# Two residual graph layers over a dense adjacency, each with layer norm

A Trainium2 kernel in raw Bass, and a series of changes to it. Each change is traced through the code, then its result is given.

The kernel keeps the features in SBUF with nodes on the partitions and streams 1024 by 1024 blocks of the adjacency through `raw`, four units to a block; `B` numbers the blocks through three phases. The scalar engine rounds each unit into `hi`, the vector engine puts the remainder into `lo`, and the tensor engine accumulates the products in `main[par]` and `side[par]`. Phases 1 and 2 form the first layer, with the lower triangle of its second product done in phase 1's dual blocks; phase 3 forms the second layer. The epilogue of a finished chunk, numbered `m`, runs as hooks inside the next chunk's blocks (the last one after all blocks): the sums are copied to `turn`, transposed back into `main[par]`, and scaled or normalised by the vector engine. Counting semaphores order everything, chiefly `hi_ready`, `lo_ready`, `unit_done`, `turn_ready`, `turned`, `released` and `normed`.

## The reference

~~~python
import numpy as np
import jax
import jax.numpy as jnp
def _softmax(x, axis=-1):
    return jax.nn.softmax(x, axis=axis)
def _gelu(x):
    return jax.nn.gelu(x, approximate=True)
def _silu(x):
    return jax.nn.silu(x)
def _sigmoid(x):
    return jax.nn.sigmoid(x)
def _layernorm(x, axis=-1, eps=1e-5):
    m = jnp.mean(x, axis=axis, keepdims=True)
    v = jnp.var(x, axis=axis, keepdims=True)
    return (x - m) / jnp.sqrt(v + eps)
def _scatter_add(tgt, idx, src, axis=0):
    return tgt.at[idx].add(src)
def _segment_sum(src, seg, n):
    return jax.ops.segment_sum(src, seg, n)
kernel_name = 'mk_adj_resnorm_d2_adj_128_ea44a4'
def setup_inputs(seed: int = 0):
    np.random.seed(seed)
    _w = jnp.asarray
    def _rec_inputs():
        import jax
        import jax.numpy as jnp
        _gk = jax.random.key(seed)
        x = -0.000929 + 1 * jax.random.normal(jax.random.fold_in(_gk, 1), (8192, 128), jnp.float32)
        _w = (1.0 + jnp.arange(8192, dtype=jnp.float32)) ** -0.5
        _w = _w / _w.mean()
        _pij = jnp.clip(0.000976562 * _w[:, None] * _w[None, :], 0.0, 1.0)
        _a = jax.random.uniform(jax.random.fold_in(_gk, 2), (8192, 8192)) < _pij
        _a = jnp.logical_or(_a, jnp.swapaxes(_a, -1, -2))
        _a = jnp.logical_or(_a, jnp.eye(8192, dtype=bool))
        _af = _a.astype(jnp.float32)
        _af = _af * jax.random.uniform(jax.random.fold_in(_gk, 3), (8192, 8192), jnp.float32, 0.05, 5.41998)
        adj = _af
        return x, adj
    x, adj = _rec_inputs()
    def _L0_gnn_setup():
        import jax, jax.numpy as jnp
        import numpy as np
        IN_F, OUT_F = (128, 128)
        R, LEV, N = (2, 2, 8192)
        JD = (R - 1) * LEV + 1
        key = jax.random.key(seed)
        ks = jax.random.split(key, 7)
        x = jax.random.normal(ks[0], (N, IN_F), dtype=jnp.float32)
        d_list = jax.random.uniform(ks[1], (JD, N), dtype=jnp.float32)
        U = jax.random.normal(ks[2], (N, N), dtype=jnp.float32)
        Vt = jax.random.normal(ks[3], (N, N), dtype=jnp.float32)
        bound = float(np.sqrt(6.0 / (IN_F + OUT_F)))
        weight = jax.random.uniform(ks[4], (IN_F, OUT_F), dtype=jnp.float32, minval=-bound, maxval=bound)
        filt = jax.random.uniform(ks[5], (JD, N), dtype=jnp.float32, minval=0.9, maxval=1.1)
        bias = jnp.zeros((OUT_F,), dtype=jnp.float32)
        return {'x': x, 'd_list': d_list, 'U': U, 'Vt': Vt, 'weight': weight, 'filt': filt, 'bias': bias}
    _L0_gnn_all = _L0_gnn_setup()
    _L0_gnn_in = {k: v for k, v in _L0_gnn_all.items() if k in ('d_list', 'weight', 'filt', 'bias', )}
    del _L0_gnn_all
    def _L1_gnn_setup():
        import jax, jax.numpy as jnp
        import numpy as np
        N, E, D = (8192, 8192, 128)
        key = jax.random.key(seed)
        k1, k2 = jax.random.split(key)
        X = jax.random.normal(k1, (N, D), dtype=jnp.float32)
        H = jax.random.uniform(k2, (N, E), dtype=jnp.float32)
        return {'X': X, 'H': H}
    _L1_gnn_all = _L1_gnn_setup()
    _L1_gnn_in = {k: v for k, v in _L1_gnn_all.items() if k in ()}
    del _L1_gnn_all
    return {
        "x": x,
        "adj": adj,
        "L0_gnn_d_list": _L0_gnn_in["d_list"],
        "L0_gnn_weight": _L0_gnn_in["weight"],
        "L0_gnn_filt": _L0_gnn_in["filt"],
        "L0_gnn_bias": _L0_gnn_in["bias"],
    }
def reference(x, adj, L0_gnn_d_list, L0_gnn_weight, L0_gnn_filt, L0_gnn_bias):
    import jax
    import jax.numpy as jnp
    def _L0_gnn_ref(x, d_list, U, Vt, weight, filt, bias):
        import jax, jax.numpy as jnp
        import numpy as np
        IN_F, OUT_F = (128, 128)
        R, LEV, N = (2, 2, 8192)
        JD = (R - 1) * LEV + 1
        xw = x @ weight
        Vxw = Vt @ xw
        scale = jnp.sum(d_list * filt * d_list, axis=0)
        out = U @ (scale[:, None] * Vxw)
        return out + bias
    def _L1_gnn_ref(X, H):
        import jax, jax.numpy as jnp
        import numpy as np
        N, E, D = (8192, 8192, 128)
        msg = jnp.matmul(H.T, X)
        inv_deg = 1.0 / H.sum(axis=0)
        inv_deg = jnp.where(jnp.isinf(inv_deg), 0.0, inv_deg)
        return msg * inv_deg[:, None]
    x = _layernorm(x + _L0_gnn_ref(x, L0_gnn_d_list, adj, adj, L0_gnn_weight, L0_gnn_filt, L0_gnn_bias), axis=-1)
    x = _layernorm(x + _L1_gnn_ref(x, adj), axis=-1)
    return x
_drawn_inputs = setup_inputs
def setup_inputs(seed=0):
    import zlib
    import numpy as np
    out = dict(_drawn_inputs(seed))
    spreads = {'L0_gnn_bias': (0.0, 0.1)}
    factors = {}
    for name, (base, spread) in spreads.items():
        noise = np.random.default_rng([zlib.crc32(name.encode()), seed]).standard_normal(out[name].shape)
        drawn = base * np.exp(spread * noise) if base else spread * noise
        out[name] = jnp.asarray(drawn.astype(out[name].dtype))
    for name, factor in factors.items():
        out[name] = (out[name] * factor).astype(out[name].dtype)
    return out
~~~

## The kernel

This version passes the check below.

~~~python
from contextlib import ExitStack
import concourse.bass as bass
from concourse import mybir
F32 = mybir.dt.float32
F32R = mybir.dt.float32r
BF16 = mybir.dt.bfloat16
U32 = mybir.dt.uint32
ALU = mybir.AluOpType
ACT = mybir.ActivationFunctionType
AX = mybir.AxisListType
P = 128
CHUNK = 1024
BANK = 512
HALVES = CHUNK // BANK
TILES = CHUNK // P
PAIR = 2
UNITS = TILES // PAIR
UNIT = PAIR * CHUNK
LO_RING = 2
EPS = 1e-5
LARGEST_WITHOUT_INVERSE = 2.0 ** -128
def build(nc, x, xT, A, AT, d, filt, weight, bias, out):
    N = x.shape[0]
    NC = N // CHUNK
    T = N // P
    NR = d.shape[1]
    assert NC % 2 == 0 and NC >= 4
    A_units = A.rearrange("(j u two p) i -> j u p two i", u=UNITS, two=PAIR, p=P)
    AT_units = AT.rearrange("(j u two p) i -> j u p two i", u=UNITS, two=PAIR, p=P)
    x_chunks = x.rearrange("(c t p) f -> c p t f", t=TILES, p=P)
    out_chunks = out.rearrange("(c t p) f -> c p t f", t=TILES, p=P)
    def first_block(phase, I):
        if phase == 1:
            return NC * I
        if phase == 2:
            return NC * NC + NC * I - I * (I - 1) // 2
        return NC * NC + NC * (NC + 1) // 2 + NC * I
    with ExitStack() as ctx:
        def sb(name, shape, dt=F32):
            return ctx.enter_context(nc.sbuf_tensor(name, shape, dt))
        def sem(name):
            return ctx.enter_context(nc.semaphore(name))
        features = sb("features", [P, 2, N])
        partial = sb("partial", [P, N])
        raw = sb("raw", [P, UNITS, UNIT])
        hi = sb("hi", [P, UNITS, UNIT], F32R)
        lo = sb("lo", [P, LO_RING, UNIT], F32R)
        HB = TILES // 2 * P
        w_hi = sb("w_hi", [P, 2, 2, HB], F32R)
        w_lo = sb("w_lo", [P, 2, 2, HB], F32R)
        turn = sb("turn", [P, CHUNK])
        rows = sb("rows", [P, TILES, P])
        deg_parts = sb("deg_parts", [P, NC, T])
        inv_deg = sb("inv_deg", [P, T])
        no_inv = sb("no_inv", [P, T], U32)
        zero_col = sb("zero_col", [P, T])
        ones = sb("ones", [P, T])
        abs_deg = sb("abs_deg", [P, T])
        d_sb = sb("d_sb", [P, NR, T])
        filt_sb = sb("filt_sb", [P, NR, T])
        scale = sb("scale", [P, T])
        w_sb = sb("w_sb", [P, P])
        bias_sb = sb("bias_sb", [P, 1])
        ident = sb("ident", [P, P])
        zeros = sb("zeros", [P, BANK], BF16)
        stats = sb("stats", [P, TILES, 6])
        mean = sb("mean", [P, TILES])
        spread = sb("spread", [P, TILES])
        var = sb("var", [P, TILES])
        eps_sb = sb("eps_sb", [P, 1])
        std = sb("std", [P, TILES])
        rstd = sb("rstd", [P, TILES])
        newton = sb("newton", [P, TILES])
        main = [ctx.enter_context(nc.psum_tensor(f"main{p}", [P, HALVES, BANK], F32)) for p in range(2)]
        side = [ctx.enter_context(nc.psum_tensor(f"side{p}", [P, HALVES, BANK], F32)) for p in range(2)]
        xt_loaded = [sem(f"xt_loaded{c}") for c in range(NC)]
        small_loaded = sem("small_loaded")
        w_loaded = sem("w_loaded")
        consts_ready = sem("consts_ready")
        xw_summed = sem("xw_summed")
        xw_ready = sem("xw_ready")
        side_zeroed = sem("side_zeroed")
        scale_step = sem("scale_step")
        raw_loaded = [sem(f"raw_loaded{u}") for u in range(UNITS)]
        hi_ready = sem("hi_ready")
        lo_ready = sem("lo_ready")
        unit_done = sem("unit_done")
        w_hi_ready = sem("w_hi_ready")
        w_lo_ready = sem("w_lo_ready")
        turn_ready = sem("turn_ready")
        turned = sem("turned")
        released = sem("released")
        x_loaded = sem("x_loaded")
        norm_step = sem("norm_step")
        var_ready = sem("var_ready")
        std_ready = sem("std_ready")
        normed = sem("normed")
        deg_step = sem("deg_step")
        stored = sem("stored")
        block = ctx.enter_context(nc.Block())
        def walk(eng, work, epilogue):
            def chunk1(I, par):
                first, _ = epilogue(1, I - 1, I - 1, 1 - par)
                work(1, I, I, NC * I, par, False, first)
                if not (isinstance(I, int) and I == NC - 1):
                    with eng.Fori(I + 1, NC) as J:
                        work(1, I, J, (NC - 1) * I + J, par, False, {})
                with eng.Fori(0, I) as J:
                    work(1, I, J, (NC - 1) * I + NC + J, par, True, {})
            work(1, 0, 0, 0, 0, False, {})
            with eng.Fori(1, NC) as J:
                work(1, 0, J, J, 0, False, {})
            with eng.Fori(0, NC // 2 - 1) as q:
                chunk1(2 * q + 1, 1)
                chunk1(2 * q + 2, 0)
            chunk1(NC - 1, 1)
            for I in range(NC):
                B = first_block(2, I)
                kind, chunk = (2, I - 1) if I else (1, NC - 1)
                first, second = epilogue(kind, chunk, NC + I - 1, (I + 1) % 2)
                work(2, I, I, B, I % 2, False, first)
                if I + 1 < NC:
                    work(2, I, I + 1, B + 1, I % 2, False, second)
                else:
                    for hook in second.values():
                        hook()
                if I + 2 < NC:
                    with eng.Fori(I + 2, NC) as J:
                        work(2, I, J, B - I + J, I % 2, False, {})
            def chunk3(I, par, kind):
                B = first_block(3, I)
                first, second = epilogue(kind, I - 1 if kind == 3 else NC - 1, 2 * NC + I - 1, 1 - par)
                work(3, I, 0, B, par, False, first)
                work(3, I, 1, B + 1, par, False, second)
                with eng.Fori(2, NC) as J:
                    work(3, I, J, B + J, par, False, {})
            chunk3(0, 0, 2)
            with eng.Fori(0, NC // 2 - 1) as q:
                chunk3(2 * q + 1, 1, 3)
                chunk3(2 * q + 2, 0, 3)
            chunk3(NC - 1, 1, 3)
            first, second = epilogue(3, NC - 1, 3 * NC - 1, 1)
            for hook in (*first.values(), *second.values()):
                hook()
        def is_first(B):
            return isinstance(B, int) and B == 0
        def operands(phase, dual):
            return slice(0, 2) if dual else slice(1, 2) if phase == 2 else slice(0, 1)
        @block.sync
        def _(sp):
            sp.dma_start(w_sb[:, :], weight).then_inc(w_loaded, 16)
            for c in range(NC):
                sp.dma_start(partial[:, c * CHUNK:(c + 1) * CHUNK],
                             xT[:, c * CHUNK:(c + 1) * CHUNK]).then_inc(xt_loaded[c], 16)
            def load(phase, I, J, B, par, dual, hooks):
                units = A_units if phase == 3 else AT_units
                for u in range(UNITS):
                    if not is_first(B):
                        sp.wait_ge(lo_ready, UNITS * B - UNITS + u + 1)
                    sp.dma_start(raw[:, u, :].rearrange("p (two i) -> p two i", two=PAIR),
                                 units[J, u, :, :, bass.ds(I * CHUNK, CHUNK)]).then_inc(raw_loaded[u], 16)
            walk(sp, load, lambda kind, chunk, m, par: ({}, {}))
        @block.gpsimd
        def _(pool):
            pool.memset(ident[:, :], 0.0).then_inc(consts_ready, 1)
            pool.wait_ge(consts_ready, 1)
            pool.affine_select(out=ident[:, :], in_=ident[:, :], compare_op=ALU.not_equal, fill=1.0,
                               base=0, pattern=[[-1, P]], channel_multiplier=1).then_inc(consts_ready, 1)
            pool.memset(zeros[:, :], 0.0).then_inc(consts_ready, 1)
            pool.memset(eps_sb[:, :], EPS).then_inc(consts_ready, 1)
            pool.memset(zero_col[:, :], 0.0).then_inc(consts_ready, 1)
            pool.memset(ones[:, :], 1.0).then_inc(consts_ready, 1)
            pool.dma_start(d_sb[:, :, :], d).then_inc(small_loaded, 16)
            pool.dma_start(filt_sb[:, :, :], filt).then_inc(small_loaded, 16)
            pool.dma_start(bias_sb[:, :], bias).then_inc(small_loaded, 16)
            with pool.Fori(0, NC) as c:
                pool.wait_ge(normed, c)
                pool.dma_start(rows[:, :, :], x_chunks[c]).then_inc(x_loaded, 16)
            with pool.Fori(0, NC) as c:
                pool.wait_ge(normed, c + NC + 1)
                pool.dma_start(out_chunks[c], rows[:, :, :]).then_inc(stored, 16)
            pool.wait_ge(stored, 16 * NC)
        @block.scalar
        def _(act):
            def split_features(phase, J, B, dual, half):
                ops = operands(phase, dual)
                if not is_first(B):
                    act.wait_ge(unit_done, UNITS * B - UNITS + 2 * half + 2)
                if dual:
                    act.wait_ge(released, J + 1)
                elif phase == 1:
                    act.wait_ge(xw_ready, NC)
                elif phase == 2:
                    act.wait_ge(released, J + 1)
                else:
                    act.wait_ge(normed, J + 1)
                act.activation(w_hi[:, half, ops, :],
                               features[:, ops, bass.ds(J * CHUNK + half * HB, HB)], ACT.Copy).then_inc(w_hi_ready, 1)
            def split(phase, I, J, B, par, dual, hooks):
                for u in range(UNITS):
                    act.wait_ge(raw_loaded[u], 16 * B + 16)
                    if not is_first(B):
                        act.wait_ge(unit_done, UNITS * B - UNITS + u + 1)
                    if phase == 1:
                        for k in range(PAIR):
                            part = slice(k * CHUNK, (k + 1) * CHUNK)
                            at = bass.ds(J * TILES + PAIR * u + k, 1)
                            done = act.activation(hi[:, u, part], raw[:, u, part], ACT.Copy,
                                                  accum_out=deg_parts[:, I, at])
                        done.then_inc(hi_ready, 1)
                    else:
                        act.activation(hi[:, u, :], raw[:, u, :], ACT.Copy).then_inc(hi_ready, 1)
                    if u % 2 == 0:
                        split_features(phase, J, B, dual, u // 2)
                    if u in hooks:
                        hooks[u]()
            def epilogue(kind, chunk, m, par):
                def copy_out():
                    if kind == 1:
                        act.wait_ge(unit_done, UNITS * NC * (m + 1))
                    else:
                        act.wait_ge(unit_done, UNITS * first_block(3, m - 2 * NC + 1))
                    act.wait_ge(turned, m)
                    if kind == 1:
                        act.activation(partial[:, bass.ds(chunk * CHUNK, CHUNK)],
                                       side[par][:, :, :].rearrange("p h n -> p (h n)"), ACT.Copy)
                    act.activation(turn[:, :], main[par][:, :, :].rearrange("p h n -> p (h n)"),
                                   ACT.Copy).then_inc(turn_ready, 1)
                def deviation():
                    act.wait_ge(var_ready, m - NC + 1)
                    act.activation(std[:, :], var[:, :], ACT.Sqrt, bias=eps_sb[:, :]).then_inc(std_ready, 1)
                if kind == 1:
                    return {3: copy_out}, {}
                if kind == 2:
                    return {}, {2: deviation}
                return {3: copy_out}, {2: deviation}
            act.wait_ge(consts_ready, 6)
            for c in range(NC):
                act.wait_ge(xw_summed, c + 1)
                banks = (main[1], side[1])[c % 2]
                act.activation(features[:, 0, c * CHUNK:(c + 1) * CHUNK],
                               banks[:, :, :].rearrange("p h n -> p (h n)"), ACT.Copy).then_inc(xw_ready, 1)
            act.wait_ge(side_zeroed, 1)
            walk(act, split, epilogue)
        @block.vector
        def _(dve):
            def split_features(phase, J, B, dual, half):
                ops = operands(phase, dual)
                dve.wait_ge(w_hi_ready, 2 * B + half + 1)
                dve.tensor_tensor(w_lo[:, half, ops, :],
                                  features[:, ops, bass.ds(J * CHUNK + half * HB, HB)],
                                  w_hi[:, half, ops, :].bitcast(F32), ALU.subtract).then_inc(w_lo_ready, 1)
            def split(phase, I, J, B, par, dual, hooks):
                for u in range(UNITS):
                    if u % 2 == 0:
                        split_features(phase, J, B, dual, u // 2)
                    dve.wait_ge(hi_ready, UNITS * B + u + 1)
                    if not (is_first(B) and u < LO_RING):
                        dve.wait_ge(unit_done, UNITS * B + u + 1 - LO_RING)
                    dve.tensor_tensor(lo[:, u % LO_RING, :], raw[:, u, :], hi[:, u, :].bitcast(F32),
                                      ALU.subtract).then_inc(lo_ready, 1)
                    if u in hooks:
                        hooks[u]()
            def invert_degrees():
                deg = inv_deg[:, :]
                dve.tensor_reduce(deg, deg_parts[:, :, :].rearrange("p c t -> p t c"), AX.X,
                                  ALU.add).then_inc(deg_step, 1)
                dve.wait_ge(deg_step, 1)
                dve.scalar_tensor_tensor(out=abs_deg[:, :], in0=deg, scalar=-1.0, in1=deg, op0=ALU.mult,
                                         op1=ALU.max).then_inc(deg_step, 1)
                dve.wait_ge(deg_step, 2)
                dve.tensor_scalar(no_inv[:, :], abs_deg[:, :], LARGEST_WITHOUT_INVERSE, None,
                                  ALU.is_le).then_inc(deg_step, 1)
                dve.wait_ge(deg_step, 3)
                dve.copy_predicated(deg, no_inv[:, :], ones[:, :]).then_inc(deg_step, 1)
                dve.wait_ge(deg_step, 4)
                dve.reciprocal(inv_deg[:, :], deg).then_inc(deg_step, 1)
                dve.wait_ge(deg_step, 5)
                dve.copy_predicated(inv_deg[:, :], no_inv[:, :], zero_col[:, :]).then_inc(deg_step, 1)
                dve.wait_ge(deg_step, 6)
            norm_steps = 9
            def epilogue(kind, chunk, m, par):
                turned_rows = main[par][:, :, :].rearrange("p h (t f) -> p (h t) f", f=P)
                tiles = bass.ds(chunk * TILES, TILES)
                columns = bass.ds(chunk * CHUNK, CHUNK)
                def per_row(column):
                    return column[:, tiles].unsqueeze(2).to_broadcast([P, TILES, P])
                def scale_rows():
                    dve.wait_ge(turned, m + 1)
                    dve.tensor_tensor(features[:, 1, columns].rearrange("p (t f) -> p t f", f=P),
                                      turned_rows, per_row(scale), ALU.mult).then_inc(released, 1)
                def add_parts():
                    dve.wait_ge(unit_done, UNITS * first_block(2, chunk + 1))
                    dve.wait_ge(turned, m)
                    dve.scalar_tensor_tensor(out=turn[:, :], in0=main[par][:, :, :].rearrange("p h n -> p (h n)"),
                                             scalar=bias_sb[:, 0:1], in1=partial[:, columns],
                                             op0=ALU.add, op1=ALU.add).then_inc(turn_ready, 1)
                def moments_of_rows():
                    step = norm_steps * (m - NC)
                    dve.wait_ge(turned, m + 1)
                    if kind == 2:
                        dve.wait_ge(x_loaded, 16 * (chunk + 1))
                        dve.tensor_tensor(rows[:, :, :], turned_rows, rows[:, :, :], ALU.add)\
                           .then_inc(released, 1)
                    else:
                        if not (isinstance(chunk, int) and chunk == 0):
                            dve.wait_ge(stored, 16 * chunk)
                        dve.tensor_tensor(rows[:, :, :], turned_rows, per_row(inv_deg), ALU.mult)\
                           .then_inc(released, 1)
                    dve.wait_ge(released, m + 1)
                    if kind == 3:
                        dve.tensor_tensor(rows[:, :, :], rows[:, :, :],
                                          features[:, 0, columns].rearrange("p (t f) -> p t f", f=P),
                                          ALU.add).then_inc(norm_step, 1)
                    else:
                        dve.sem_inc(norm_step, 1)
                    dve.wait_ge(norm_step, step + 1)
                    for t in range(TILES):
                        done = dve.bn_stats(stats[:, t, :], rows[:, t, :])
                    done.then_inc(norm_step, 1)
                    dve.wait_ge(norm_step, step + 2)
                    even, odd = stats[:, :, 0:3], stats[:, :, 3:6]
                    dve.tensor_tensor(mean[:, :], even[:, :, 1], odd[:, :, 1], ALU.add)
                    dve.tensor_tensor(spread[:, :], even[:, :, 1], odd[:, :, 1], ALU.subtract)
                    dve.tensor_tensor(var[:, :], even[:, :, 2], odd[:, :, 2], ALU.add).then_inc(norm_step, 1)
                    dve.wait_ge(norm_step, step + 3)
                    dve.tensor_scalar(mean[:, :], mean[:, :], 0.5, None, ALU.mult)
                    dve.scalar_tensor_tensor(out=spread[:, :], in0=spread[:, :], scalar=0.25, in1=spread[:, :],
                                             op0=ALU.mult, op1=ALU.mult).then_inc(norm_step, 1)
                    dve.wait_ge(norm_step, step + 4)
                    dve.scalar_tensor_tensor(out=var[:, :], in0=var[:, :], scalar=1.0 / P, in1=spread[:, :],
                                             op0=ALU.mult, op1=ALU.add).then_inc(var_ready, 1)
                def norm_rows():
                    step = norm_steps * (m - NC)
                    dve.wait_ge(std_ready, m - NC + 1)
                    dve.wait_ge(var_ready, m - NC + 1)
                    dve.reciprocal(rstd[:, :], std[:, :]).then_inc(norm_step, 1)
                    dve.wait_ge(norm_step, step + 5)
                    dve.tensor_tensor(newton[:, :], rstd[:, :], rstd[:, :], ALU.mult).then_inc(norm_step, 1)
                    dve.wait_ge(norm_step, step + 6)
                    dve.scalar_tensor_tensor(out=newton[:, :], in0=var[:, :], scalar=EPS, in1=newton[:, :],
                                             op0=ALU.add, op1=ALU.mult).then_inc(norm_step, 1)
                    dve.wait_ge(norm_step, step + 7)
                    dve.tensor_scalar(newton[:, :], newton[:, :], -0.5, 1.5, ALU.mult, ALU.add).then_inc(norm_step, 1)
                    dve.wait_ge(norm_step, step + 8)
                    dve.tensor_tensor(rstd[:, :], rstd[:, :], newton[:, :], ALU.mult).then_inc(norm_step, 1)
                    dve.wait_ge(norm_step, step + 9)
                    for t in range(TILES):
                        if kind == 2:
                            to = features[:, 0, bass.ds(chunk * CHUNK + t * P, P)]
                        else:
                            to = rows[:, t, :]
                        done = dve.tensor_scalar(to, rows[:, t, :], mean[:, t:t + 1], rstd[:, t:t + 1],
                                                 ALU.subtract, ALU.mult)
                    done.then_inc(normed, 1)
                    if kind == 2 and isinstance(chunk, int) and chunk == NC - 1:
                        invert_degrees()
                if kind == 1:
                    return {3: scale_rows}, {}
                if kind == 2:
                    return {1: add_parts, 3: moments_of_rows}, {3: norm_rows}
                return {3: moments_of_rows}, {3: norm_rows}
            dve.memset(side[0][:, :, :], 0.0).then_inc(side_zeroed, 1)
            dve.wait_ge(small_loaded, 48)
            dve.tensor_tensor(filt_sb[:, :, :], d_sb[:, :, :], filt_sb[:, :, :], ALU.mult).then_inc(scale_step, 1)
            dve.wait_ge(scale_step, 1)
            dve.tensor_tensor(filt_sb[:, :, :], filt_sb[:, :, :], d_sb[:, :, :], ALU.mult).then_inc(scale_step, 1)
            dve.wait_ge(scale_step, 2)
            dve.tensor_tensor(scale[:, :], filt_sb[:, 0, :], filt_sb[:, 1, :], ALU.add).then_inc(scale_step, 1)
            for r in range(2, NR):
                dve.wait_ge(scale_step, r + 1)
                dve.tensor_tensor(scale[:, :], scale[:, :], filt_sb[:, r, :], ALU.add).then_inc(scale_step, 1)
            dve.wait_ge(scale_step, NR + 1)
            dve.wait_ge(consts_ready, 6)
            walk(dve, split, epilogue)
        @block.tensor
        def _(pe):
            def multiply(phase, I, J, B, par, dual, hooks):
                into = (main[par], side[par])
                for u in range(UNITS):
                    half, base = u // 2, (u % 2) * PAIR * P
                    weights = [[w[:, half, op, base + k * P:base + (k + 1) * P] for k in range(PAIR)]
                               for w in (w_hi, w_lo) for op in range(2)]
                    start = u == 0 and hooks is not None and "start" in hooks
                    def add(tile, w, first):
                        for n, op in enumerate((0, 1) if dual else (1,) if phase == 2 else (0,)):
                            for k in range(PAIR):
                                for b in range(HALVES):
                                    done = pe.matmul(into[n][:, b, :], weights[2 * w + op][k],
                                                     tile[:, k * CHUNK + b * BANK:k * CHUNK + (b + 1) * BANK],
                                                     start=first and k == 0, stop=False, skip_group_check=True)
                        return done
                    if u % 2 == 0:
                        pe.wait_ge(w_lo_ready, 2 * B + half + 1)
                    pe.wait_ge(hi_ready, UNITS * B + u + 1)
                    add(hi[:, u, :], 0, start)
                    add(hi[:, u, :], 1, False)
                    pe.wait_ge(lo_ready, UNITS * B + u + 1)
                    add(lo[:, u % LO_RING, :], 0, False).then_inc(unit_done, 1)
                    if hooks and u in hooks:
                        hooks[u]()
            def work(phase, I, J, B, par, dual, hooks):
                first = (phase == 3 and isinstance(J, int) and J == 0) or (phase < 3 and J is I)
                if first:
                    n = NC * (phase - 1) + I
                    if not (isinstance(n, int) and n < 2):
                        pe.wait_ge(released, n - 1)
                    elif n == 1:
                        pass
                    if phase == 1 and not (isinstance(I, int) and I == 0):
                        for b in range(HALVES):
                            pe.matmul(side[par][:, b, :], zeros[:, 0:P], zeros[:, :], start=True, stop=False,
                                      skip_group_check=True)
                    hooks = {**hooks, "start": True}
                multiply(phase, I, J, B, par, dual, hooks)
            def epilogue(kind, chunk, m, par):
                def transpose():
                    pe.wait_ge(turn_ready, m + 1)
                    for h in range(HALVES):
                        for t in range(BANK // P):
                            done = pe.transpose(main[par][:, h, t * P:(t + 1) * P],
                                                turn[:, h * BANK + t * P:h * BANK + (t + 1) * P], ident[:, :])
                    done.then_inc(turned, 1)
                return {2: transpose}, {}
            pe.wait_ge(w_loaded, 16)
            pe.wait_ge(consts_ready, 6)
            for c in range(NC):
                pe.wait_ge(xt_loaded[c], 16)
                if c >= 2:
                    pe.wait_ge(xw_ready, c - 1)
                banks = (main[1], side[1])[c % 2]
                for t in range(TILES):
                    done = pe.matmul(banks[:, t * P // BANK, t * P % BANK:t * P % BANK + P],
                                     partial[:, c * CHUNK + t * P:c * CHUNK + (t + 1) * P], w_sb[:, :],
                                     start=True, stop=True, skip_group_check=True)
                done.then_inc(xw_summed, 1)
            pe.wait_ge(xw_ready, NC)
            walk(pe, work, epilogue)
def kernel(x, adj, L0_gnn_d_list, L0_gnn_weight, L0_gnn_filt, L0_gnn_bias):
    import numpy as np
    import concourse.bacc as bacc
    from concourse.bass_utils import run_bass_kernel_spmd
    def by_row_tile(a):
        a = np.asarray(a)
        return np.ascontiguousarray(a.reshape(a.shape[0], -1, P).transpose(2, 0, 1))
    x, adj, bias = np.asarray(x), np.asarray(adj), np.asarray(L0_gnn_bias)
    arrays = {
        "x": np.ascontiguousarray(x),
        "xT": np.ascontiguousarray(x.T),
        "A": np.ascontiguousarray(adj),
        "AT": np.ascontiguousarray(adj.T),
        "d": by_row_tile(L0_gnn_d_list),
        "filt": by_row_tile(L0_gnn_filt),
        "weight": np.ascontiguousarray(np.asarray(L0_gnn_weight)),
        "bias": np.ascontiguousarray(bias.reshape(P, 1)),
    }
    nc = bacc.Bacc("TRN2", target_bir_lowering=False, num_devices=1)
    args = [nc.dram_tensor(name, a.shape, F32, kind="ExternalInput").ap() for name, a in arrays.items()]
    out = nc.dram_tensor("out", x.shape, F32, kind="ExternalOutput").ap()
    build(nc, *args, out)
    r = run_bass_kernel_spmd(nc, [arrays], core_ids=[0])
    return r.results[0]["out"]
~~~

## The check

Each version is built for the chip and then run in the instruction-level simulator with its race detector on. The run must end, and the outputs must be finite and agree with the reference within bounds. A version can fail by a data race (a PSUM bank conflict among them), a semaphore race, a deadlock, NaN or inf, wrong values, a read of memory that it has not written, or a refusal by the build. The simulator fills memory that was never written with NaN and refuses most reads of bytes that still belong to an earlier tile.

## Change 1, to the kernel above

~~~diff
--- before.py
+++ after.py
@@ -90,13 +90,12 @@
         turn_ready = sem("turn_ready")
         turned = sem("turned")
         released = sem("released")
-        x_loaded = sem("x_loaded")
+        rows_moved = sem("rows_moved")
         norm_step = sem("norm_step")
         var_ready = sem("var_ready")
         std_ready = sem("std_ready")
         normed = sem("normed")
         deg_step = sem("deg_step")
-        stored = sem("stored")
         block = ctx.enter_context(nc.Block())
         def walk(eng, work, epilogue):
             def chunk1(I, par):
@@ -173,13 +172,14 @@
             pool.dma_start(d_sb[:, :, :], d).then_inc(small_loaded, 16)
             pool.dma_start(filt_sb[:, :, :], filt).then_inc(small_loaded, 16)
             pool.dma_start(bias_sb[:, :], bias).then_inc(small_loaded, 16)
-            with pool.Fori(0, NC) as c:
+            pool.dma_start(rows[:, :, :], x_chunks[0]).then_inc(rows_moved, 16)
+            with pool.Fori(1, NC) as c:
                 pool.wait_ge(normed, c)
-                pool.dma_start(rows[:, :, :], x_chunks[c]).then_inc(x_loaded, 16)
+                pool.dma_start(rows[:, :, :], x_chunks[c]).then_inc(rows_moved, 16)
             with pool.Fori(0, NC) as c:
                 pool.wait_ge(normed, c + NC + 1)
-                pool.dma_start(out_chunks[c], rows[:, :, :]).then_inc(stored, 16)
-            pool.wait_ge(stored, 16 * NC)
+                pool.dma_start(out_chunks[c], rows[:, :, :]).then_inc(rows_moved, 16)
+            pool.wait_ge(rows_moved, 32 * NC)
         @block.scalar
         def _(act):
             def split_features(phase, J, B, dual, half):
@@ -187,11 +187,11 @@
                 if not is_first(B):
                     act.wait_ge(unit_done, UNITS * B - UNITS + 2 * half + 2)
                 if dual:
-                    act.wait_ge(released, J + 1)
+                    act.wait_ge(released, J + 2)
                 elif phase == 1:
                     act.wait_ge(xw_ready, NC)
                 elif phase == 2:
-                    act.wait_ge(released, J + 1)
+                    act.wait_ge(released, J + 2)
                 else:
                     act.wait_ge(normed, J + 1)
                 act.activation(w_hi[:, half, ops, :],
@@ -220,7 +220,7 @@
                         act.wait_ge(unit_done, UNITS * NC * (m + 1))
                     else:
                         act.wait_ge(unit_done, UNITS * first_block(3, m - 2 * NC + 1))
-                    act.wait_ge(turned, m)
+                    act.wait_ge(turned, m + 1)
                     if kind == 1:
                         act.activation(partial[:, bass.ds(chunk * CHUNK, CHUNK)],
                                        side[par][:, :, :].rearrange("p h n -> p (h n)"), ACT.Copy)
@@ -240,6 +240,8 @@
                 banks = (main[1], side[1])[c % 2]
                 act.activation(features[:, 0, c * CHUNK:(c + 1) * CHUNK],
                                banks[:, :, :].rearrange("p h n -> p (h n)"), ACT.Copy).then_inc(xw_ready, 1)
+            act.wait_ge(xw_ready, NC)
+            act.sem_inc(released, 1)
             act.wait_ge(side_zeroed, 1)
             walk(act, split, epilogue)
         @block.vector
@@ -291,23 +293,22 @@
                                       turned_rows, per_row(scale), ALU.mult).then_inc(released, 1)
                 def add_parts():
                     dve.wait_ge(unit_done, UNITS * first_block(2, chunk + 1))
-                    dve.wait_ge(turned, m)
+                    dve.wait_ge(turned, m + 1)
                     dve.scalar_tensor_tensor(out=turn[:, :], in0=main[par][:, :, :].rearrange("p h n -> p (h n)"),
                                              scalar=bias_sb[:, 0:1], in1=partial[:, columns],
                                              op0=ALU.add, op1=ALU.add).then_inc(turn_ready, 1)
                 def moments_of_rows():
                     step = norm_steps * (m - NC)
-                    dve.wait_ge(turned, m + 1)
+                    dve.wait_ge(turned, m + 2)
                     if kind == 2:
-                        dve.wait_ge(x_loaded, 16 * (chunk + 1))
+                        dve.wait_ge(rows_moved, 16 * (chunk + 1))
                         dve.tensor_tensor(rows[:, :, :], turned_rows, rows[:, :, :], ALU.add)\
                            .then_inc(released, 1)
                     else:
-                        if not (isinstance(chunk, int) and chunk == 0):
-                            dve.wait_ge(stored, 16 * chunk)
+                        dve.wait_ge(rows_moved, 16 * (NC + chunk))
                         dve.tensor_tensor(rows[:, :, :], turned_rows, per_row(inv_deg), ALU.mult)\
                            .then_inc(released, 1)
-                    dve.wait_ge(released, m + 1)
+                    dve.wait_ge(released, m + 2)
                     if kind == 3:
                         dve.tensor_tensor(rows[:, :, :], rows[:, :, :],
                                           features[:, 0, columns].rearrange("p (t f) -> p t f", f=P),
@@ -403,10 +404,8 @@
                 first = (phase == 3 and isinstance(J, int) and J == 0) or (phase < 3 and J is I)
                 if first:
                     n = NC * (phase - 1) + I
-                    if not (isinstance(n, int) and n < 2):
-                        pe.wait_ge(released, n - 1)
-                    elif n == 1:
-                        pass
+                    if not is_first(n):
+                        pe.wait_ge(released, n)
                     if phase == 1 and not (isinstance(I, int) and I == 0):
                         for b in range(HALVES):
                             pe.matmul(side[par][:, b, :], zeros[:, 0:P], zeros[:, :], start=True, stop=False,
@@ -434,7 +433,7 @@
                                      partial[:, c * CHUNK + t * P:c * CHUNK + (t + 1) * P], w_sb[:, :],
                                      start=True, stop=True, skip_group_check=True)
                 done.then_inc(xw_summed, 1)
-            pe.wait_ge(xw_ready, NC)
+            pe.sem_inc(turned, 1)
             walk(pe, work, epilogue)
 def kernel(x, adj, L0_gnn_d_list, L0_gnn_weight, L0_gnn_filt, L0_gnn_bias):
     import numpy as np
~~~

The change counts the loads and stores of `rows` on one semaphore, `rows_moved`, and starts `released` and `turned` one higher, with new thresholds at a number of their waits. Two things are to be checked: whether each wait on `rows_moved` can be met only once the transfer it stands for has landed, and whether `scale_rows` reads `main[par]` only after that epilogue's transposes have finished.

`rows` has 8 loads and 8 stores, each adding 16. Load `c` follows `normed` of `c`, whose epilogue had waited for `16 * c`. Store `c` follows `normed` of `c + 9`, whose epilogue had waited for `16 * (8 + c)`. Only one transfer is in flight at a time, so every threshold up to the final 256 means landed data.

`pe.sem_inc(turned, 1)` sets `turned` to 1 before `walk`, and each epilogue's transposes add 1. `scale_rows` still has `dve.wait_ge(turned, m + 1)`, so for `m = 0` it asks for 1 and no transpose is needed. In block 8 the hook follows the fourth `lo`, which waited for `hi_ready` of 36. The scalar engine posts that count before its `copy_out` copies `main[0]` into `turn`.

Both engines therefore read the banks of `main[0]` with no wait between them, which the Trainium skill's page "PSUM — Partial Sum Buffer" counts as a collision, reads included. The transposes come later still, behind `turn_ready`, so `scale_rows` would also take untransposed sums.

Verdict: it fails with a data race.

Result: the version failed with a data race.

~~~text
PsumBankConflict: PSUM bank conflict (core 0): DVE READ(main0) and the earlier Activation READ(main0) both use PSUM bank 0, partitions 0-31, and nothing orders them: the earlier instruction is Activation instruction #100 and engine DVE is only synchronized with Activation instructions through #98. Two engines may not access one 2048-byte PSUM bank within the same 32-partition quadrant at the same time, reads included and whether or not their bytes overlap (here partitions 0-127 on Activation and 0-127 on DVE): the bank is one single-ported RAM per partition and the hardware does not arbitrate. On trn2 the NEFF runs to completion and NRT reports TRAINIUM_NC_ERROR_TYPE_PSUM_COLLISION (NRT_EXEC_COMPLETED_WITH_ERR, code 1004), a colliding read can return corrupted data and a colliding Activation or DVE write is mostly dropped; measured for every pairing of a PE write, an Activation read or write and a DVE read or write in one block, clean across quadrants and across banks. Order the two with a semaphore wait, or put them on different banks. (neuron-cc's scheduler fences such pairs, in a pass concourse does not run; Tile serializes the accesses to each PSUM bank.)
[cut]
~~~

## Change 2, to the kernel above

~~~diff
--- before.py
+++ after.py
@@ -90,13 +90,12 @@
         turn_ready = sem("turn_ready")
         turned = sem("turned")
         released = sem("released")
-        x_loaded = sem("x_loaded")
+        rows_moved = sem("rows_moved")
         norm_step = sem("norm_step")
         var_ready = sem("var_ready")
         std_ready = sem("std_ready")
         normed = sem("normed")
         deg_step = sem("deg_step")
-        stored = sem("stored")
         block = ctx.enter_context(nc.Block())
         def walk(eng, work, epilogue):
             def chunk1(I, par):
@@ -173,13 +172,14 @@
             pool.dma_start(d_sb[:, :, :], d).then_inc(small_loaded, 16)
             pool.dma_start(filt_sb[:, :, :], filt).then_inc(small_loaded, 16)
             pool.dma_start(bias_sb[:, :], bias).then_inc(small_loaded, 16)
-            with pool.Fori(0, NC) as c:
+            pool.dma_start(rows[:, :, :], x_chunks[0]).then_inc(rows_moved, 16)
+            with pool.Fori(1, NC) as c:
                 pool.wait_ge(normed, c)
-                pool.dma_start(rows[:, :, :], x_chunks[c]).then_inc(x_loaded, 16)
+                pool.dma_start(rows[:, :, :], x_chunks[c]).then_inc(rows_moved, 16)
             with pool.Fori(0, NC) as c:
                 pool.wait_ge(normed, c + NC + 1)
-                pool.dma_start(out_chunks[c], rows[:, :, :]).then_inc(stored, 16)
-            pool.wait_ge(stored, 16 * NC)
+                pool.dma_start(out_chunks[c], rows[:, :, :]).then_inc(rows_moved, 16)
+            pool.wait_ge(rows_moved, 32 * NC)
         @block.scalar
         def _(act):
             def split_features(phase, J, B, dual, half):
@@ -240,6 +240,8 @@
                 banks = (main[1], side[1])[c % 2]
                 act.activation(features[:, 0, c * CHUNK:(c + 1) * CHUNK],
                                banks[:, :, :].rearrange("p h n -> p (h n)"), ACT.Copy).then_inc(xw_ready, 1)
+            act.wait_ge(xw_ready, NC)
+            act.sem_inc(released, 1)
             act.wait_ge(side_zeroed, 1)
             walk(act, split, epilogue)
         @block.vector
@@ -286,28 +288,27 @@
                 def per_row(column):
                     return column[:, tiles].unsqueeze(2).to_broadcast([P, TILES, P])
                 def scale_rows():
-                    dve.wait_ge(turned, m + 1)
+                    dve.wait_ge(turned, m + 2)
                     dve.tensor_tensor(features[:, 1, columns].rearrange("p (t f) -> p t f", f=P),
                                       turned_rows, per_row(scale), ALU.mult).then_inc(released, 1)
                 def add_parts():
                     dve.wait_ge(unit_done, UNITS * first_block(2, chunk + 1))
-                    dve.wait_ge(turned, m)
+                    dve.wait_ge(turned, m + 1)
                     dve.scalar_tensor_tensor(out=turn[:, :], in0=main[par][:, :, :].rearrange("p h n -> p (h n)"),
                                              scalar=bias_sb[:, 0:1], in1=partial[:, columns],
                                              op0=ALU.add, op1=ALU.add).then_inc(turn_ready, 1)
                 def moments_of_rows():
                     step = norm_steps * (m - NC)
-                    dve.wait_ge(turned, m + 1)
+                    dve.wait_ge(turned, m + 2)
                     if kind == 2:
-                        dve.wait_ge(x_loaded, 16 * (chunk + 1))
+                        dve.wait_ge(rows_moved, 16 * (chunk + 1))
                         dve.tensor_tensor(rows[:, :, :], turned_rows, rows[:, :, :], ALU.add)\
                            .then_inc(released, 1)
                     else:
-                        if not (isinstance(chunk, int) and chunk == 0):
-                            dve.wait_ge(stored, 16 * chunk)
+                        dve.wait_ge(rows_moved, 16 * (NC + chunk))
                         dve.tensor_tensor(rows[:, :, :], turned_rows, per_row(inv_deg), ALU.mult)\
                            .then_inc(released, 1)
-                    dve.wait_ge(released, m + 1)
+                    dve.wait_ge(released, m + 2)
                     if kind == 3:
                         dve.tensor_tensor(rows[:, :, :], rows[:, :, :],
                                           features[:, 0, columns].rearrange("p (t f) -> p t f", f=P),
@@ -403,10 +404,8 @@
                 first = (phase == 3 and isinstance(J, int) and J == 0) or (phase < 3 and J is I)
                 if first:
                     n = NC * (phase - 1) + I
-                    if not (isinstance(n, int) and n < 2):
-                        pe.wait_ge(released, n - 1)
-                    elif n == 1:
-                        pass
+                    if not is_first(n):
+                        pe.wait_ge(released, n)
                     if phase == 1 and not (isinstance(I, int) and I == 0):
                         for b in range(HALVES):
                             pe.matmul(side[par][:, b, :], zeros[:, 0:P], zeros[:, :], start=True, stop=False,
@@ -434,7 +433,7 @@
                                      partial[:, c * CHUNK + t * P:c * CHUNK + (t + 1) * P], w_sb[:, :],
                                      start=True, stop=True, skip_group_check=True)
                 done.then_inc(xw_summed, 1)
-            pe.wait_ge(xw_ready, NC)
+            pe.sem_inc(turned, 1)
             walk(pe, work, epilogue)
 def kernel(x, adj, L0_gnn_d_list, L0_gnn_weight, L0_gnn_filt, L0_gnn_bias):
     import numpy as np
~~~

The change merges `x_loaded` and `stored` into `rows_moved`, starts `released` and `turned` one higher, and raises their thresholds in the vector and tensor code. Two things are to be checked: whether `split_features` on the scalar engine reads `features[:, 1]` only after `scale_rows` has written that chunk, and whether `copy_out` overwrites `turn` only after the previous transposes have read it.

`released` starts at 1, so the unchanged `act.wait_ge(released, J + 1)` counts only the `scale_rows` of chunks 0 to `J - 1`. Chunk `J` is scaled in the vector engine's block `8 * (J + 1)`. A dual block first reads it at `8 * (J + 1) + 7`; chunk 7, scaled in block 64, is first read in block 71. `split_features` also waits for `unit_done` of `4 * B - 2`, which needs `lo` subtractions of block `B - 1`, six blocks after `scale_rows`. VectorE's queue is strict FIFO and the awaited `lo_ready` increment comes from a `lo` subtraction issued after `scale_rows`, so the chunk is written first.

`copy_out` keeps `act.wait_ge(turned, m)`, which with the starting 1 leaves out the transposes of epilogue `m - 1`. Its `unit_done` threshold, `32 * (m + 1)` or `4 * first_block(3, chunk + 1)`, asks for every block of the finished chunk. Those transposes stand in that chunk's first block, between units 2 and 3. By the Trainium skill's "PSUM — Partial Sum Buffer" matmuls complete in program order, and a transpose is a matmul, so `turn` has been read.

Verdict: it passes the check.

Result: the version passed the check.

## Change 3, on top of change 2

~~~diff
--- before.py
+++ after.py
@@ -187,11 +187,11 @@
                 if not is_first(B):
                     act.wait_ge(unit_done, UNITS * B - UNITS + 2 * half + 2)
                 if dual:
-                    act.wait_ge(released, J + 1)
+                    act.wait_ge(released, J + 2)
                 elif phase == 1:
                     act.wait_ge(xw_ready, NC)
                 elif phase == 2:
-                    act.wait_ge(released, J + 1)
+                    act.wait_ge(released, J + 2)
                 else:
                     act.wait_ge(normed, J + 1)
                 act.activation(w_hi[:, half, ops, :],
@@ -220,7 +220,7 @@
                         act.wait_ge(unit_done, UNITS * NC * (m + 1))
                     else:
                         act.wait_ge(unit_done, UNITS * first_block(3, m - 2 * NC + 1))
-                    act.wait_ge(turned, m)
+                    act.wait_ge(turned, m + 1)
                     if kind == 1:
                         act.activation(partial[:, bass.ds(chunk * CHUNK, CHUNK)],
                                        side[par][:, :, :].rearrange("p h n -> p (h n)"), ACT.Copy)
~~~

The change raises by one the scalar engine's thresholds on `released` in `split_features` and on `turned` in `copy_out`. Two things are to be checked: whether `released` can reach `J + 2` without work that itself waits on that `split_features`, and whether `turned` can reach `m + 1` before the transposes that need the `turn` written by that same `copy_out`.

`released` starts at 1, so `J + 2` stands for that 1 plus the `scale_rows` of chunks 0 to `J`. The `scale_rows` of chunk `J` is hook 3 of the vector engine's block `8 * (J + 1)`. It needs that block's `lo` units, the transposes in the tensor engine's same block, and the `copy_out` in the scalar engine's same block. The first dual block reading chunk `J` is `8 * (J + 1) + 7`, and phase 2 reaches chunk 7 in block 71 against a `scale_rows` in block 64. All that the count needs lies seven blocks earlier in every program, so no circle closes.

`turned` has 1 from `pe.sem_inc(turned, 1)` and 1 from each epilogue's transposes, so `m + 1` asks for epilogues 0 to `m - 1`; those of epilogue `m` would make it `m + 2`. For `m = 0` the increment before `walk` suffices. For `m = 16` the threshold is 17: epilogue 15 transposes in block 100, from a `turn` that `add_parts` wrote, and this `copy_out` stands in block 108.

Verdict: it passes the check.

Result: the version passed the check.

## Change 4, on top of change 3

~~~diff
--- before.py
+++ after.py
@@ -174,7 +174,7 @@
             pool.dma_start(bias_sb[:, :], bias).then_inc(small_loaded, 16)
             pool.dma_start(rows[:, :, :], x_chunks[0]).then_inc(rows_moved, 16)
             with pool.Fori(1, NC) as c:
-                pool.wait_ge(normed, c)
+                pool.wait_ge(released, c + 1)
                 pool.dma_start(rows[:, :, :], x_chunks[c]).then_inc(rows_moved, 16)
             with pool.Fori(0, NC) as c:
                 pool.wait_ge(normed, c + NC + 1)
~~~

The change makes the gpsimd loop that loads `rows` wait for `released` to reach `c + 1`, where it waited for `normed` to reach `c`. Two things are to be checked: whether a `rows_moved` of `16 * (chunk + 1)` means that `rows` holds that chunk when `moments_of_rows` adds it, and whether `norm_rows` has finished with the previous chunk in `rows` before the next load overwrites it.

`released` starts at 1 and each phase 1 `scale_rows` adds 1. Load 1 asks for 2, met by chunk 0's `scale_rows` in block 8; load 7 asks for 8, met by chunk 6's in block 56. The first kind 2 `moments_of_rows` runs in block 72. All eight loads into the single `rows` are thus free to go before any chunk is added, and the wait for 16 is met while `rows` holds a later chunk's data.

`normed` rises only in `norm_rows`, and each `norm_rows` comes behind a wait on `rows_moved`. In the version it starts from, that chain placed every load after the previous one had landed and been used. `scale_rows` waits on `turned` alone, so `pool.wait_ge(released, c + 1)` carries no wait on `rows_moved`.

At `c = 1` the write of chunk 1 into `rows` is therefore unordered against the write of chunk 0. Both go through the gpsimd queue, and sharing a queue does not order two DMAs' writes. This meets the check before block 72; on a chip chunk 0 would still receive another chunk's `x`.

Verdict: it fails with a data race.

Result: the version failed with a data race.

~~~text
RaceCondition: Single-core race (core 0)
WRITE(rows) without proper synchronization with prior op WRITE(rows) that updates rows_moved to 16, but this WRITE only waited on rows_moved >= 0. Both are SDMA packets (numbered per (queue, engine) ring, over the whole run, in the order their producers registered them): prior is packets on SWDGE queue 0 (qPoolDynamic) engines 0,1,2,3,4,5,6,7,8,9,10,11,12,13,14,15 (#3 on engine 0); current is packets on SWDGE queue 0 (qPoolDynamic) engines 0,1,2,3,4,5,6,7,8,9,10,11,12,13,14,15 (#4 on engine 0): same ring (engine 0), but no packet from #3 up to (not including) #4 carries DMB or WB, and a bit on [cut]
[cut]
~~~

## Change 5, on top of change 3

~~~diff
--- before.py
+++ after.py
@@ -191,7 +191,7 @@
                 elif phase == 1:
                     act.wait_ge(xw_ready, NC)
                 elif phase == 2:
-                    act.wait_ge(released, J + 2)
+                    act.wait_ge(released, J + 1)
                 else:
                     act.wait_ge(normed, J + 1)
                 act.activation(w_hi[:, half, ops, :],
~~~

The change lowers the phase 2 wait on `released` in the scalar engine's `split_features` from `J + 2` to `J + 1`. Two things are to be checked: whether `scale_rows` has written chunk `J` of `features[:, 1]` before the phase 2 activation reads it, and whether the other waits on that path order the two engines for the last chunk, which is scaled during phase 2's first block.

`released` starts at 1, so `J + 1` counts the `scale_rows` of chunks 0 to `J - 1` and leaves out chunk `J`'s own. For `J` from 0 to 6 the scalar engine has already waited: the dual blocks 57 to 63 of phase 1's last chunk ask for `J + 2`, ending at 8 in block 63, which is 1 plus seven `scale_rows`. Phase 2 starts at block 64, so those seven chunks of `features[:, 1]` are written.

Chunk 7 is scaled by epilogue 7, hook 3 of the vector engine's block 64. Phase 2's first row takes `J` in order, so chunk 7 is first read in block 71. There `act.wait_ge(unit_done, UNITS * B - UNITS + 2 * half + 2)` asks for 282, the second unit of block 70, which the tensor engine runs after `lo_ready` of 282. That count needs 22 `lo` subtractions issued after `scale_rows`, on a strict FIFO engine, so their `lo_ready` increments come after its write. For later rows the tensor engine has also waited for `released` of 9 or more, which includes epilogue 7.

Verdict: it passes the check.

Result: the version passed the check.
